# A change to a kernel

A Trainium2 kernel in raw Bass. Each change is traced through the code before it is run; then its result is given, and at the end why.

## The inputs

From the reference program:

~~~python
kernel_name = 'mk_seq_postln_d1_jaxref_r4_91b065'
~~~

The reference program's inputs, by name, type and shape:

~~~text
L0_attn_hidden_states: float32 [8, 1024, 256]
L0_attn_Wq: float32 [256, 256]
L0_attn_bq: float32 [256]
L0_attn_Wk: float32 [256, 256]
L0_attn_bk: float32 [256]
L0_attn_Wv: float32 [256, 256]
L0_attn_bv: float32 [256]
L0_attn_Wo: float32 [256, 256]
L0_attn_bo: float32 [256]
L0_ffn_ln1_g: float32 [256]
L0_ffn_ln1_b: float32 [256]
L0_ffn_w1: float32 [1024, 256]
L0_ffn_b1: float32 [1024]
L0_ffn_ln2_g: float32 [1024]
L0_ffn_ln2_b: float32 [1024]
L0_ffn_w2: float32 [256, 1024]
L0_ffn_b2: float32 [256]
~~~

## The kernel

This version passes the check below. Parts that the changes do not touch are left out, as marked.

~~~python
from contextlib import ExitStack
import concourse.bass as bass
from concourse import mybir
F32 = mybir.dt.float32
F32R = mybir.dt.float32r
ALU = mybir.AluOpType
ACT = mybir.ActivationFunctionType
AX = mybir.AxisListType
P = 128
ATTN_EPS = 1e-6
LN_EPS = 1e-5
SCALE_FLOOR = 1e-5
class Uses:
    def __init__(self, first, bank, banks):
        self.first, self.bank, self.banks, self.k = first, bank, banks, 0
    def take(self):
        k = self.k
        self.k += 1
        return self.first + k, (self.bank + k) % self.banks
class Half:
    def __init__(self, n, lap=0):
        self.n, self.lap, self.par = n, lap, n % 2
    def at(self, per_half, k=0):
        return per_half * self.n + k + 2 * per_half * self.lap
    def ahead(self, d):
        return Half(self.n + d, self.lap)
def block_kernel(nc, x, Wq, bq, Wk, bk, Wv, bv, Wo, bo, ln1_g, ln1_b, w1, b1, ln2_g, ln2_b, w2, b2, out):
    B, S, E = x.shape
    HID = w1.shape[0]
    HEADS = 16
    HD = E // HEADS
    TOK = 512
    NH = B * S // TOK
    NT = TOK // P
    EC = E // P
    HC = HID // P
# ... lines 37 to 42 left out
    for n in range(NH + 1):
        near, late = n < NH - 2, n >= 1
# ... lines 45 to 49 left out
    def t_uses(h):
        return Uses(T_AT[h.n] + 2 * T_PER * h.lap, T_AT[h.n] % 3, 3)
    def m_uses(h):
        return Uses(M_AT[h.n] + 2 * M_PER * h.lap, M_AT[h.n] % 2, 2)
    def f_uses(h):
        return Uses(F_AT[h.n] + 2 * F_PER * h.lap, F_AT[h.n] % 2, 2)
# ... lines 56 to 59 left out
    out_v = out.rearrange("b s e -> (b s) e").rearrange("(n p t) e -> p n t e", p=P, t=NT)
    with ExitStack() as ctx:
        def sb(name, shape, dt=F32):
            return ctx.enter_context(nc.sbuf_tensor(name, shape, dt))
        def sem(name):
            return ctx.enter_context(nc.semaphore(name))
        T = [ctx.enter_context(nc.psum_tensor(f"T{i}", [P, 512], F32)) for i in range(3)]
        M = [ctx.enter_context(nc.psum_tensor(f"M{i}", [P, 512], F32)) for i in range(2)]
        F = [ctx.enter_context(nc.psum_tensor(f"F{i}", [P, 512], F32)) for i in range(2)]
        state = ctx.enter_context(nc.psum_tensor("state", [P, 512], F32))
        ident = sb("ident", [P, P])
# ... lines 71 to 77 stand in the diff
        wkv_lo = sb("wkv_lo", [P, EC, 2 * E], F32R)
        wo_hi = sb("wo_hi", [P, EC, E], F32R)
        wo_lo = sb("wo_lo", [P, EC, E], F32R)
        w1_t = sb("w1_t", [P, EC, HID], F32R)
        w2_t = sb("w2_t", [P, HC, E], F32R)
        VEC = {"bq": (0, EC), "g1": (EC, EC), "c1": (2 * EC, EC), "b1": (3 * EC, HC),
               "g2": (3 * EC + HC, HC), "c2": (3 * EC + 2 * HC, HC)}
        NV = 3 * EC + 3 * HC
# ... lines 86 to 88 left out
        gc2 = sb("gc2", [P, HC, 2])
        gc2_hi = sb("gc2_hi", [P, HC, 2], F32R)
        gc2_lo = sb("gc2_lo", [P, HC, 2], F32R)
        c1_parts = sb("c1_parts", [P, EC, 2], F32R)
        b1_lo = sb("b1_lo", [P, HC])
# ... lines 94 to 99 left out
        b1_all = sb("b1_all", [P, HC])
# ... lines 101 to 108 left out
        step = sb("step", [P, 2])
        x_in = sb("x_in", [P, 2, NT, E])
        xt_hi = sb("xt_hi", [P, EC, TOK], F32R)
        xt_lo = sb("xt_lo", [P, EC, TOK], F32R)
# ... lines 113 to 121 left out
        attn = sb("attn", [P, NT, E])
        at_hi = sb("at_hi", [P, EC, TOK], F32R)
        at_lo = sb("at_lo", [P, EC, TOK], F32R)
# ... lines 125 to 128 left out
        ht_hi, ht_lo = at_hi, at_lo
# ... lines 130 to 133 left out
        y2 = sb("y2", [P, 2, NT, E])
        st1 = sb("st1", [P, NT, 6])
        mv1 = sb("mv1", [P, NT, 2])
        var1 = sb("var1", [P, 2, NT])
        r1 = sb("r1", [P, 2, NT])
        st2 = sb("st2", [P, NT, 2, 6])
        mv2 = sb("mv2", [P, NT, 2])
        var2 = sb("var2", [P, NT])
        minus_mean2 = sb("minus_mean2", [P, NT])
        r2 = sb("r2", [P, NT])
        r2_step = sb("r2_step", [P, NT])
        shift2 = sb("shift2", [P, NT])
        mean_rows = sb("mean_rows", [P, 2, E])
        st3 = sb("st3", [P, NT, 6])
        mv3 = sb("mv3", [P, NT, 2])
        var3 = sb("var3", [P, NT])
        r3 = sb("r3", [P, NT])
# ... lines 151 to 170 left out
        t_filled, t_drained = sem("t_filled"), sem("t_drained")
        m_filled, m_drained = sem("m_filled"), sem("m_drained")
        f_filled = sem("f_filled")
# ... lines 174 to 183 left out
        a_hi_made = sem("a_hi_made")
        x_bo_made = sem("x_bo_made")
        ln1_step = sem("ln1_step")
        r1_made = sem("r1_made")
        x1_made = sem("x1_made")
        x1_e_made = sem("x1_e_made")
        mean_rows_made = sem("mean_rows_made")
        x1_c_made = sem("x1_c_made")
        z_made = sem("z_made")
        h_hi_made = sem("h_hi_made")
        gelu_made = sem("gelu_made")
        g_hi_made = sem("g_hi_made")
        g_lo_made = sem("g_lo_made")
        ln2_step = sem("ln2_step")
        r2_made = sem("r2_made")
# ... lines 199 to 204 stand in the diff
        def f32(ap):
            return ap.bitcast(F32)
        def load_vectors(eng, vectors):
# ... lines 208 to 212 left out
        def _(sp):
            def load_x(h):
                sp.dma_start(x_in[:, h.par], x_v[:, h.at(1)]).then_inc(x_loaded[h.par], 16)
            def load_w(i, w):
                sp.dma_start(w_raw[i][:, 0:EC, :], w.rearrange("(c p) e -> p c e", p=P)).then_inc(w_loaded[i], 16)
# ... lines 218 to 222 left out
            sp.dma_start(bk_row, bk.rearrange("(a e) -> a e", a=1).to_broadcast([2, E])).then_inc(rows_loaded, 16)
            for dst, v in ((bv_all, bv), (bo_all, bo), (b2_all, b2)):
                sp.dma_start(dst[:], v.rearrange("(a e) -> a e", a=1).to_broadcast([P, E])).then_inc(rows_loaded, 16)
# ... lines 226 to 231 left out
            for n in (0, 1):
                sp.wait_ge(t_filled, X_TURNED[n])
                sp.wait_ge(x_bo_made, n + 1)
                load_x(Half(n + 2))
            def half(h):
                if h.n + 4 < NH:
                    sp.wait_ge(t_filled, T_AT[h.n] + 2 * T_PER * h.lap)
                    sp.wait_ge(x_bo_made, h.at(1, 3))
                    load_x(h.ahead(4))
                if h.n >= 2:
                    store(h.ahead(-2))
            def store(h):
                sp.wait_ge(out_made, h.at(NT, NT))
                sp.dma_start(out_v[:, h.at(1)], y2[:, h.par]).then_inc(out_free[h.par], 16)
            half(Half(0))
            half(Half(1))
# ... lines 248 to 259 stand in the diff
            pool.memset(head_mask[:], 1.0).then_inc(setup_made, 1)
            pool.wait_ge(setup_made, 2)
            pool.affine_select(out=ident[:], in_=ident[:], compare_op=ALU.not_equal, fill=1.0, base=0,
# ... lines 263 to 270 left out
            pool.memset(minus_half[:], -0.5).then_inc(setup_made, 1)
# ... lines 272 to 274 left out
            def rows_plus_bo(h):
                pool.wait_ge(x_loaded[h.par], 16 * (h.n // 2 + 1) + 16 * h.lap)
                pool.tensor_tensor(x_bo[:, h.par], x_in[:, h.par], bo_all[:, None, :].to_broadcast([P, NT, E]),
                                   ALU.add).then_inc(x_bo_made, 1)
            pool.wait_ge(rows_loaded, 64)
            rows_plus_bo(Half(0))
            rows_plus_bo(Half(1))
            def carry_wait():
# ... lines 283 to 289 stand in the diff
                pool.tensor_tensor(shift2[:], minus_mean2[:], r2_step[:], ALU.mult).then_inc(r2_made, 1)
            def take_mean2(h):
                for t in range(NT + 1):
                    if t < NT:
                        pool.wait_ge(r2_made, h.at(3, 3))
                        if t >= 2:
                            pool.wait_ge(x1_c_made, h.at(NT, t - 1))
                        pool.tensor_tensor(mean_rows[:, t % 2], c_all[:], shift2[:, t:t + 1].to_broadcast([P, E]),
                                           ALU.mult).then_inc(mean_rows_made, 1)
                    if t >= 1:
                        pool.wait_ge(mean_rows_made, h.at(NT, t))
                        pool.tensor_tensor(x1_e[:, h.par, t - 1], x1_e[:, h.par, t - 1], mean_rows[:, (t - 1) % 2],
                                           ALU.add).then_inc(x1_c_made, 1)
# ... lines 303 to 309 stand in the diff
                pool.tensor_tensor(shift3[:], mean_r3[:], minus_ones[:], ALU.mult).then_inc(r3_made, 1)
            def make_out(h):
                pool.wait_ge(r3_made, h.at(3, 3))
                for t in range(NT):
                    if t == 0:
# ... lines 315 to 337 stand in the diff
                if h.n == 0:
                    pool.wait_ge(consts_made, 2)
# ... lines 340 to 345 stand in the diff
            half(Half(1))
# ... lines 347 to 361 stand in the diff
                u, bank = tu.take()
                after(pe, t_drained, u - 2)
                for at, src in tiles:
                    mm = pe.transpose(T[bank][:, at * P:at * P + P], src, ident[:])
                mm.then_inc(t_filled, 1)
            def turn_x(h, tu):
                pe.wait_ge(x_loaded[h.par], 16 * (h.n // 2 + 1) + 16 * h.lap)
                for c in range(EC):
                    turn(tu, [(t, x_in[:, h.par, t, c * P:c * P + P]) for t in range(NT)])
            def project_q(h, c, fu):
                _, bank = fu.take()
                if h.n >= 3:
                    pe.wait_ge(gelu_made, h.ahead(-3).at(HC, HC - EC + c + 1))
# ... lines 375 to 382 left out
                mm.then_inc(f_filled, 1)
            def project_kv(t, mu):
                u, bank = mu.take()
                after(pe, m_drained, u - 1)
# ... lines 387 to 392 left out
            def sum_state(h, kv_drained):
                if h.par == 0 and h.n >= 2:
                    pe.wait_ge(kv_made, (h.n // 2) * 2 * EC + 2 * EC * h.lap)
                pe.wait_ge(m_drained, kv_drained)
                for t in range(NT):
                    for c in range(EC):
                        first = h.par == 0 and t == 0
                        last = h.par == 1 and t == NT - 1
                        mm = pe.matmul(state[:, c * AW:c * AW + P + 1], k_sb[:, t, c * P:c * P + P],
                                       v_sb[:, t, c, 0:P + 1], start=first and c == 0, stop=last,
                                       skip_group_check=True)
                if h.par == 1:
                    mm.then_inc(state_summed, 1)
            def attend(h, t, tu):
                if t == 0:
                    pe.wait_ge(kv_made, (h.n // 2 + 1) * 2 * EC + 2 * EC * h.lap)
                    pe.wait_ge(q_made, h.at(EC, EC))
                u, bank = tu.take()
                pe.wait_ge(t_drained, u - 2)
                for c in range(EC):
# ... lines 413 to 419 stand in the diff
                for ec in range(EC):
                    for a, w in ((at_hi, wo_hi), (at_lo, wo_hi), (at_hi, wo_lo)):
                        mm = pe.matmul(M[bank][:, 0:E], a[:, ec, t * P:t * P + P], w[:, ec],
                                       start=(k == 0), stop=(k == 3 * EC - 1))
                        k += 1
                mm.then_inc(m_filled, 1)
            def turn_gelu(h, part, t, tu):
                pe.wait_ge(gelu_made, h.at(HC, part * 4 + 4))
                turn(tu, [(i, g[:, part * 4 + i, t * P:t * P + P]) for i in range(4)])
            def feed_1(h, j, fu):
                _, bank = fu.take()
                if j >= EC:
                    pe.wait_ge(gelu_made, h.at(HC, j - 1))
                elif h.n < NH - 2:
                    pe.wait_ge(q_made, h.ahead(2).at(EC, j + 1))
                else:
                    pe.wait_ge(gelu_made, h.ahead(-1).at(HC, HC - EC + j + 1))
                k = 0
                for ec in range(EC):
                    for part in (ht_hi, ht_lo):
                        mm = pe.matmul(F[bank][:], w1_t[:, ec, j * P:j * P + P], part[:, ec],
                                       start=(k == 0), stop=(k == 2 * EC - 1))
                        k += 1
# ... lines 443 to 451 stand in the diff
                mm.then_inc(m_filled, 1)
            pe.wait_ge(setup_made, 10)
            tu, mu, fu = Uses(0, 0, 3), Uses(0, 0, 2), Uses(0, 0, 2)
            def turn_square(i):
                pe.wait_ge(w_loaded[i], 16)
                turn(tu, [(ec * EC + oc, w_raw[i][:, oc, ec * P:ec * P + P]) for ec in range(EC) for oc in range(EC)])
            w1_q = w1_raw.rearrange("p a (b e) -> p (a b) e", e=E)
            w2_q = w2_raw.rearrange("p (c a) e -> p c (a e)", c=EC)
            def turn_w1(ec, tu):
                for q in range(2):
                    turn(tu, [(i, w1_q[:, 4 * q + i, ec * P:ec * P + P]) for i in range(4)])
            def turn_w2(q, tu):
                turn(tu, [(i * EC + dc, w2_q[:, dc, (2 * q + i) * P:(2 * q + i) * P + P])
# ... lines 465 to 472 left out
            pe.wait_ge(t_drained, u - 2)
            pe.transpose(T[bank][:, 0:NV], vec_rows, ident[0:NV, 0:NV]).then_inc(t_filled, 1)
            pe.wait_ge(t_drained, x_turned)
# ... lines 476 to 482 left out
            pe.wait_ge(t_drained, u - 2)
# ... lines 484 to 488 left out
            pe.wait_ge(t_drained, x_turned)
# ... lines 490 to 501 left out
            pe.wait_ge(t_drained, u - 2)
# ... lines 503 to 509 left out
            def w2_times_rows(tu):
                u, bank = tu.take()
                pe.wait_ge(t_drained, u)
# ... lines 513 to 517 left out
            def spread_rows(tu):
                u, bank = tu.take()
                pe.wait_ge(t_drained, u)
# ... lines 521 to 523 left out
            def half(h):
                tu, mu, fu = t_uses(h), m_uses(h), f_uses(h)
                near, late = h.n < NH - 2, h.n >= 1
                if near:
                    pe.wait_ge(t_drained, tu.first - (NT if late else 0))
# ... lines 529 to 535 left out
                attn_drained = tu.first + tu.k
                if near:
                    project_kv(0, mu)
                pe.wait_ge(t_drained, attn_drained)
                for c in range(EC):
                    turn(tu, [(t, attn[:, t, c * P:c * P + P]) for t in range(NT)])
                a_turned = tu.first + tu.k
# ... lines 543 to 550 left out
                pe.wait_ge(t_drained, a_turned)
# ... lines 552 to 558 left out
                if near:
                    for t in range(2, NT):
                        project_kv(t, mu)
                    kv_drained = mu.first + mu.k
                pe.wait_ge(z_made, h.at(NT, NT))
                for c in range(EC):
                    turn(tu, [(t, z[:, t, c * P:c * P + P]) for t in range(NT)])
                h_turned = tu.first + tu.k
# ... lines 567 to 572 left out
                pe.wait_ge(t_drained, h_turned)
                for j in range(HC):
                    feed_1(h, j, fu)
                    if late and j in FEED_2_AFTER:
                        feed_2(h.ahead(-1), 1 + FEED_2_AFTER.index(j), mu)
                    if h.n == 0 and j == 1:
                        spread_rows(tu)
                    if j == 2 and h.n < NH - 3:
                        turn_x(h.ahead(3), tu)
                    if j >= 4:
                        turn_gelu(h, 0, j - 4, tu)
            half(Half(0))
            half(Half(1))
# ... lines 586 to 599 stand in the diff
                for c in range(EC):
                    u, bank = tu.take()
                    act.wait_ge(t_filled, u + 1)
                    act.activation(dst[:, c], T[bank][:], ACT.Identity,
                                   scale=1.0 if scale is None else vcol(scale, c)).then_inc(sem_made, 1)
            def exps_q(h, c, fu):
                u, bank = fu.take()
                act.wait_ge(f_filled, u + 1)
                after(act, q_made, h.ahead(-1).at(EC, c + 1))
                act.activation(exp_q[:, c], F[bank][:], ACT.Relu, scale=-1.0,
                               bias=minus_bq[:, c:c + 1]).then_inc(relu_q_made, 1)
                act.wait_ge(relu_q_made, h.at(EC, c + 1))
                act.activation(exp_q[:, c], exp_q[:, c], ACT.Exp, scale=-1.0).then_inc(exp_q_made, 1)
            def keys_values(h, t, mu):
                u, bank = mu.take()
                act.wait_ge(m_filled, u + 1)
                act.activation(v_sb[:, t, :, 0:P], M[bank][:, E:2 * E].rearrange("p (c m) -> p c m", c=EC),
                               ACT.Identity)
                after(act, m_drained, u - 1)
                act.activation(exp_k[:, t % 2], M[bank][:, 0:E], ACT.Relu, scale=-1.0,
# ... lines 620 to 625 stand in the diff
            tu, mu, fu = Uses(0, 0, 3), Uses(0, 0, 2), Uses(0, 0, 2)
            def weight_hi(dst):
                u, bank = tu.take()
                act.wait_ge(t_filled, u + 1)
                act.activation(dst, T[bank][:].rearrange("p (c e) -> p c e", c=EC),
                               ACT.Identity).then_inc(w_hi_made, 1)
            load_vectors(act, (("bq", bq), ("g1", ln1_g), ("c1", ln1_b)))
# ... lines 633 to 635 left out
            hi_parts(x_hi_made, xt_hi, tu)
# ... lines 637 to 655 left out
            def half(h):
                tu, mu, fu = t_uses(h), m_uses(h), f_uses(h)
                near, late = h.n < NH - 2, h.n >= 1
# ... lines 659 to 662 left out
                if near:
                    exps_q(h.ahead(2), 0, fu)
                    keys_values(h.ahead(2), 0, mu)
                hi_parts(a_hi_made, at_hi, tu)
                for t in range(NT):
                    tu.take()
                if near:
                    keys_values(h.ahead(2), 1, mu)
                    exps_q(h.ahead(2), 1, fu)
# ... lines 672 to 676 left out
                hi_parts(h_hi_made, ht_hi, tu, scale="g1")
                if h.n == 0:
                    for _ in range(2):
# ... lines 680 to 691 stand in the diff
                        hi_parts(x_hi_made, xt_hi, tu)
                make_g_hi(h, HC - 1)
                if h.n < NH - 3:
                    act.activation(table[:, 1:2], ones[:, 0:1], ACT.Exp)
            half(Half(0))
            half(Half(1))
# ... lines 698 to 705 stand in the diff
                for c in range(EC):
                    u, bank = tu.take()
                    dve.wait_ge(sem_made, made + c + 1)
                    if scale is None:
                        ins = dve.tensor_tensor(lo[:, c], T[bank][:], f32(hi[:, c]), ALU.subtract)
                    else:
                        ins = dve.scalar_tensor_tensor(lo[:, c], T[bank][:], vcol(scale, c), f32(hi[:, c]),
                                                       ALU.mult, ALU.subtract)
                    ins.then_inc(t_drained, 1)
            def make_q(h, c, fu):
                _, bank = fu.take()
                dve.wait_ge(exp_q_made, h.at(EC, c + 1))
                dve.scalar_tensor_tensor(q_t[:, h.par, c], F[bank][:], bq_plus_1[:, c:c + 1], exp_q[:, c],
                                         ALU.add, ALU.max).then_inc(q_made, 1)
            def make_k(h, t, mu):
                _, bank = mu.take()
                dve.wait_ge(exp_k_made, h.at(NT, t + 1))
                dve.tensor_tensor(k_sb[:, t], exp_k[:, t % 2], M[bank][:, 0:E], ALU.max).then_inc(m_drained, 1)
            def carry_wait():
                dve.memset(unused[:, 3:4], 0.0)
            def make_kv(h):
# ... lines 727 to 731 left out
                for c in range(EC):
                    dve.scalar_tensor_tensor(kv_raw[:, c], bv_all[:, c * P:c * P + P], k_sum[:, c],
                                             state[:, c * AW:c * AW + P], ALU.mult, ALU.add).then_inc(state_step, 1)
                dve.wait_ge(state_step, 3 * done + 3)
                for c in range(EC):
                    dve.tensor_tensor(kv[:, c, 0:P], kv_raw[:, c], head_mask[:].rearrange("p h m -> p (h m)"),
                                      ALU.mult).then_inc(kv_made, 1)
                    dve.tensor_scalar(kv[:, c, P:AW], head_mask[:, :, 0], k_sum[:, c], None,
                                      ALU.mult).then_inc(kv_made, 1)
            def attn_sums(bank):
                return T[bank][:, 0:EC * AW].rearrange("p (c w) -> p c w", c=EC)
            def make_attn(h, tu, pair):
                tiles = [(t, *tu.take()) for t in (pair, pair + 1)]
                for t, u, bank in tiles:
                    dve.wait_ge(t_filled, u + 1)
                    dve.tensor_scalar(den[:, t].rearrange("p (c h) -> p c h", c=EC), attn_sums(bank)[:, :, P:AW],
                                      ATTN_EPS, None, ALU.add).then_inc(attn_step, 1)
                for i, (t, u, bank) in enumerate(tiles):
                    dve.wait_ge(attn_step, h.at(2 * NT, 2 * pair + 1 + i))
                    dve.reciprocal(inv_den[:, t], den[:, t]).then_inc(attn_step, 1)
                for i, (t, u, bank) in enumerate(tiles):
                    dve.wait_ge(attn_step, h.at(2 * NT, 2 * pair + 3 + i))
                    dve.tensor_tensor(attn[:, t].rearrange("p (c h m) -> p c h m", c=EC, h=HB),
                                      attn_sums(bank)[:, :, 0:P].rearrange("p c (h m) -> p c h m", h=HB),
                                      inv_den[:, t].rearrange("p (c h) -> p c h", c=EC)[:, :, :, None]
                                      .to_broadcast([P, EC, HB, HD]), ALU.mult).then_inc(t_drained, 1)
            def gelu_stats(part, t, tu):
                u, bank = tu.take()
                dve.wait_ge(t_filled, u + 1)
                dve.bn_stats(st2[:, t, part], T[bank][:]).then_inc(t_drained, 1)
            def gelu_moments(h, stats_drained):
                dve.wait_ge(t_drained, stats_drained)
                after(dve, r2_made, h.at(3, 0))
                carry_wait()
                for t in range(NT):
                    dve.bn_aggr(mv2[:, t], st2[:, t].rearrange("p a s -> p (a s)")).then_inc(ln2_step, 1)
                dve.wait_ge(ln2_step, h.at(NT + 2, NT))
                dve.tensor_scalar(var2[:], mv2[:, :, 1], LN_EPS, None, ALU.add).then_inc(ln2_step, 1)
                dve.tensor_scalar(minus_mean2[:], mv2[:, :, 0], -1.0, None, ALU.mult).then_inc(ln2_step, 1)
            def make_y1(h, mu):
                dve.wait_ge(x_bo_made, h.at(1, 1))
                after(dve, x1_made, h.at(NT, 0))
                for t in range(NT + 1):
                    if t < NT:
                        u, bank = mu.take()
                        dve.wait_ge(m_filled, u + 1)
                        dve.tensor_tensor(y1[:, t], M[bank][:, 0:E], x_bo[:, h.par, t], ALU.add).then_inc(m_drained, 1)
                    if t >= 1:
                        dve.wait_ge(m_drained, u if t < NT else u + 1)
                        dve.bn_stats(st1[:, t - 1], y1[:, t - 1]).then_inc(ln1_step, 1)
                dve.wait_ge(ln1_step, h.at(2 * NT + 2, NT))
                carry_wait()
                for t in range(NT):
                    dve.bn_aggr(mv1[:, t], st1[:, t]).then_inc(ln1_step, 1)
                dve.wait_ge(ln1_step, h.at(2 * NT + 2, 2 * NT))
                dve.tensor_scalar(var1[:, 0], mv1[:, :, 1], LN_EPS, None, ALU.add).then_inc(ln1_step, 1)
                dve.tensor_scalar(var1[:, 1], mv1[:, :, 1], 1.0 + LN_EPS, LN_EPS * LN_EPS, ALU.mult,
                                  ALU.add).then_inc(ln1_step, 1)
            def make_z(h):
                if h.n < NH - 2:
                    dve.wait_ge(q_made, h.ahead(2).at(EC, EC))
                dve.wait_ge(r1_made, h.at(4, 1))
                for t in range(NT):
                    dve.tensor_scalar(z[:, t], y1[:, t], mv1[:, t, 0:1], r1[:, 1, t:t + 1], ALU.subtract,
                                      ALU.mult).then_inc(z_made, 1)
            def make_y2(h, t, mu):
                u, bank = mu.take()
                if t == 0:
                    dve.wait_ge(out_free[h.par], 16 * (h.n // 2 + 1) + 16 * h.lap)
                dve.wait_ge(m_filled, u + 1)
# ... lines 802 to 811 stand in the diff
                for t in range(NT):
# ... lines 813 to 818 stand in the diff
                                         ALU.subtract).then_inc(g_lo_made, 1)
            steps = [0]
            def done(ins):
# ... lines 822 to 825 left out
            tu, mu, fu = Uses(0, 0, 3), Uses(0, 0, 2), Uses(0, 0, 2)
            def weight_lo(n, hi, lo):
                u, bank = tu.take()
                dve.wait_ge(w_hi_made, n)
                dve.tensor_tensor(lo, T[bank][:].rearrange("p (c e) -> p c e", c=EC), f32(hi),
                                  ALU.subtract).then_inc(t_drained, 1)
# ... lines 832 to 838 left out
            dve.tensor_copy(vec[:], T[bank][:, 0:NV]).then_inc(t_drained, 1)
            dve.wait_ge(t_drained, u + 1)
# ... lines 841 to 879 left out
            dve.tensor_scalar(mean_abs[:], T[bank][:, 0:2], 1.0 / (E * HID), SCALE_FLOOR, ALU.mult,
                              ALU.max).then_inc(t_drained, 1)
            dve.wait_ge(t_drained, u + 1)
# ... lines 883 to 890 left out
            def clip_w1(ec):
                for q in range(2):
                    u, bank = tu.take()
                    dve.wait_ge(t_filled, u + 1)
                    dve.tensor_scalar(w1_t[:, ec, q * 512:q * 512 + 512], T[bank][:], -1.0, None,
                                      ALU.max).then_inc(t_drained, 1)
            def clip_w2(q, tu):
                u, bank = tu.take()
                dve.wait_ge(t_filled, u + 1)
                dve.tensor_scalar(w2_t[:, 2 * q:2 * q + 2], T[bank][:].rearrange("p (i e) -> p i e", i=2), -1.0, None,
                                  ALU.max).then_inc(t_drained, 1)
# ... lines 902 to 918 left out
            for par in (0, 1):
                dve.memset(unused[:, par:par + 1], 0.0).then_inc(out_free[par], 16)
# ... lines 921 to 928 left out
            dve.scalar_tensor_tensor(b1_all[:], products[:, :, 0], step[:, 0:1], b1_lo[:], ALU.mult,
                                     ALU.add).then_inc(t_drained, 1)
            dve.wait_ge(t_drained, u + 1)
# ... lines 932 to 934 left out
            def make_ce_rows(tu):
                u, bank = tu.take()
                dve.wait_ge(t_filled, u + 1)
                dve.tensor_copy(ce_rows[:], T[bank][0:2, 0:E]).then_inc(t_drained, 1)
            def make_ce(tu):
# ... lines 940 to 945 left out
                dve.memset(unused[:, 2:3], 0.0).then_inc(t_drained, 1)
            def half(h):
                tu, mu, fu = t_uses(h), m_uses(h), f_uses(h)
                near, late = h.n < NH - 2, h.n >= 1
# ... lines 950 to 978 left out
                stats_drained = tu.first + tu.k
# ... lines 980 to 982 left out
                if late:
                    gelu_moments(h.ahead(-1), stats_drained)
# ... lines 985 to 988 left out
                for j in range(HC):
                    if late and j == 0:
                        make_y2(h.ahead(-1), 0, mu)
                    if j >= 4:
                        gelu_stats(0, j - 4, tu)
                    make_g_lo(h, j)
                    if h.n == 0 and j == 1:
                        make_ce(tu)
                    if late and j in FEED_2_AFTER:
                        t = 1 + FEED_2_AFTER.index(j)
                        make_y2(h.ahead(-1), t, mu)
                    if j == 2 and h.n < NH - 3:
                        lo_parts(x_hi_made, h.ahead(3).at(EC), xt_hi, xt_lo, tu)
            half(Half(0))
            half(Half(1))
# ... lines 1004 to 1021 stand in the diff
PREP_TERN1 = 17
PREP_TERN2 = 23
PREP_END = 27
X_TURNED = (3, 9)
# ... lines 1026 to 1032 stand in the diff
def kernel(**inputs):
    import numpy as _np
    import concourse.bacc as _bacc
    from concourse import mybir as _mybir
# ... lines 1037 to 1048 left out
~~~

## The check

Each version is built for the chip and then run in the instruction-level simulator with its race detector on. The run must end, and the outputs must be finite and agree with the reference within bounds. A version can fail by a data race, a semaphore race, a deadlock, NaN or inf, wrong values, a read of memory that it has not written, or a refusal by the build. The simulator fills memory that was never written with NaN and refuses most reads of bytes that still belong to an earlier tile. The race detector takes semaphore waits and drains, with what follows from them, as order. Queue order serves between TensorE's matmuls and transposes, except in the row-tile case below; on another engine it does not order a compute instruction's write after an earlier compute instruction's read, whatever the distance. It also counts as data races, when nothing orders them, two engines on one PSUM bank and 32-partition quadrant, reads included; two matmuls from different row tiles of one tiling mode into one bank and quadrant; and two Pool instructions in which different Q7 cores both read or both write the same 16 partitions, the cores being counted from each operand's start partition. A wait on an engine's compute instruction covers its earlier compute instructions. Most reads of SBUF or PSUM bytes last written under another tensor's name are refused, padding included.

## Change 1, to the kernel above

~~~diff
--- before.py
+++ after.py
@@ -71,7 +71,7 @@
         ones = sb("ones", [P, P])
         ones_r = sb("ones_r", [2, P], F32R)
         head_mask = sb("head_mask", [P, HB, HD])
-        minus_half = sb("minus_half", [P, 2 * NT])
+        minus_half = sb("minus_half", [P, NT])
         wq_hi = sb("wq_hi", [P, EC, E], F32R)
         wq_lo = sb("wq_lo", [P, EC, E], F32R)
         wkv_hi = sb("wkv_hi", [P, EC, 2 * E], F32R)
@@ -199,6 +199,7 @@
         ln3_step = sem("ln3_step")
         r3_made = sem("r3_made")
         out_made = sem("out_made")
+        last_out_made = sem("last_out_made")
         out_free = [sem("out_free_0"), sem("out_free_1")]
         def vcol(name, k):
             return vec[:, VEC[name][0] + k:VEC[name][0] + k + 1]
@@ -248,12 +249,17 @@
             with sp.Fori(0, LAPS) as lap:
                 half(Half(2, lap))
                 half(Half(3, lap))
-            for n in TAIL:
+            for n in PEELED:
                 half(Half(n))
+            store(Half(NH - 4))
+            store(Half(NH - 3))
             store(Half(NH - 2))
-            store(Half(NH - 1))
+            last = Half(NH - 1)
+            for t in (0, 2):
+                sp.wait_ge(last_out_made, t + 2)
+                sp.dma_start(out_v[:, last.n, t:t + 2], y2[:, last.par, t:t + 2]).then_inc(out_free[last.par], 16)
             for par in (0, 1):
-                sp.wait_ge(out_free[par], 16 * (NH // 2 + 1))
+                sp.wait_ge(out_free[par], 16 * (NH // 2 + 1 + par))
         @block.gpsimd
         def _(pool):
             pool.memset(ident[:], 0.0).then_inc(setup_made, 1)
@@ -283,7 +289,7 @@
                 pool.tensor_tensor(pool_unused[:], minus_ones[:, 0:1], minus_ones[:, 0:1], ALU.mult)
             def power2(h):
                 pool.wait_ge(ln2_step, h.at(NT + 2, NT + 2))
-                pool.tensor_tensor(r2[:], var2[:], minus_half[:, 0:NT], ALU.pow).then_inc(r2_made, 1)
+                pool.tensor_tensor(r2[:], var2[:], minus_half[:], ALU.pow).then_inc(r2_made, 1)
                 pool.wait_ge(r2_made, h.at(3, 1))
                 pool.tensor_tensor(r2_step[:], r2[:], step[:, 1:2].to_broadcast([P, NT]), ALU.mult).then_inc(r2_made, 1)
                 pool.wait_ge(r2_made, h.at(3, 2))
@@ -303,7 +309,7 @@
             def power3(h):
                 pool.wait_ge(ln3_step, h.at(2 * NT + 1, 2 * NT + 1))
                 after(pool, out_made, h.at(NT))
-                pool.tensor_tensor(r3[:], var3[:], minus_half[:, 0:NT], ALU.pow).then_inc(r3_made, 1)
+                pool.tensor_tensor(r3[:], var3[:], minus_half[:], ALU.pow).then_inc(r3_made, 1)
                 pool.wait_ge(r3_made, h.at(3, 1))
                 pool.tensor_tensor(mean_r3[:], mv3[:, :, 0], r3[:], ALU.mult).then_inc(r3_made, 1)
                 pool.wait_ge(r3_made, h.at(3, 2))
@@ -315,23 +321,15 @@
                         carry_wait()
                     pool.tensor_scalar(y2[:, h.par, t], y2[:, h.par, t], r3[:, t:t + 1], shift3[:, t:t + 1],
                                        ALU.mult, ALU.add).then_inc(out_made, 1)
-            def half(h):
+            def power1(h):
                 pool.wait_ge(ln1_step, h.at(2 * NT + 2, 2 * NT + 2))
-                pool.tensor_tensor(r1[:, 1], var1[:, 1], minus_half[:, 0:NT], ALU.pow).then_inc(r1_made, 1)
-                pool.tensor_tensor(r1[:, 0], var1[:, 0], minus_half[:, 0:NT], ALU.pow).then_inc(r1_made, 1)
+                pool.tensor_tensor(r1[:, 1], var1[:, 1], minus_half[:], ALU.pow).then_inc(r1_made, 1)
+                pool.tensor_tensor(r1[:, 0], var1[:, 0], minus_half[:], ALU.pow).then_inc(r1_made, 1)
                 pool.wait_ge(r1_made, h.at(4, 2))
                 pool.tensor_tensor(mean_r1[:], mv1[:, :, 0], r1[:, 0], ALU.mult).then_inc(r1_made, 1)
                 pool.wait_ge(r1_made, h.at(4, 3))
                 pool.tensor_tensor(shift1[:], mean_r1[:], minus_ones[:], ALU.mult).then_inc(r1_made, 1)
-                pool.wait_ge(r1_made, h.at(4, 4))
-                if h.n >= 1:
-                    power2(h.ahead(-1))
-                    pool.wait_ge(x1_e_made, h.at(1, 0))
-                    take_mean2(h.ahead(-1))
-                if h.n < NH - 2:
-                    rows_plus_bo(h.ahead(2))
-                if h.n >= 2:
-                    power3(h.ahead(-2))
+            def first_rows(h):
                 for t in range(NT):
                     pool.tensor_scalar(x1_e[:, h.par, t], y1[:, t], r1[:, 0, t:t + 1], shift1[:, t:t + 1],
                                        ALU.mult, ALU.add).then_inc(x1_made, 1)
@@ -340,6 +338,17 @@
                 pool.wait_ge(x1_made, h.at(NT, NT))
                 pool.tensor_tensor(x1_e[:, h.par], x1_e[:, h.par], e_all[:, None, :].to_broadcast([P, NT, E]),
                                    ALU.add).then_inc(x1_e_made, 1)
+            def half(h):
+                power1(h)
+                pool.wait_ge(r1_made, h.at(4, 4))
+                if h.n >= 1:
+                    power2(h.ahead(-1))
+                    pool.wait_ge(x1_e_made, h.at(1, 0))
+                    take_mean2(h.ahead(-1))
+                rows_plus_bo(h.ahead(2))
+                if h.n >= 2:
+                    power3(h.ahead(-2))
+                first_rows(h)
                 if h.n >= 2:
                     make_out(h.ahead(-2))
             half(Half(0))
@@ -347,15 +356,30 @@
             with pool.Fori(0, LAPS) as lap:
                 half(Half(2, lap))
                 half(Half(3, lap))
-            for n in TAIL:
+            for n in PEELED:
                 half(Half(n))
-            power3(Half(NH - 2))
-            power2(Half(NH - 1))
+            a, b = Half(NH - 2), Half(NH - 1)
+            pool.wait_ge(x1_e_made, a.n)
+            power2(a.ahead(-1))
+            take_mean2(a.ahead(-1))
+            power1(a)
+            pool.wait_ge(r1_made, a.at(4, 4))
+            power3(a.ahead(-2))
+            first_rows(a)
+            make_out(a.ahead(-2))
+            power1(b)
+            pool.wait_ge(r1_made, b.at(4, 4))
+            power3(b.ahead(-2))
+            power2(a)
+            take_mean2(a)
+            make_out(b.ahead(-2))
+            first_rows(b)
+            power3(a)
+            make_out(a)
             pool.wait_ge(x1_e_made, NH)
-            take_mean2(Half(NH - 1))
-            make_out(Half(NH - 2))
-            power3(Half(NH - 1))
-            make_out(Half(NH - 1))
+            power2(b)
+            take_mean2(b)
+            power3(b)
         @block.tensor
         def _(pe):
             def turn(tu, tiles):
@@ -413,7 +437,7 @@
                     mm = pe.matmul(T[bank][:, c * AW:c * AW + AW], q_t[:, h.par, c, t * P:t * P + P],
                                    kv[:, c], start=True, stop=True)
                 mm.then_inc(t_filled, 1)
-            def project_o(t, mu):
+            def project_o(t, mu, at_hi=at_hi, at_lo=at_lo):
                 u, bank = mu.take()
                 pe.wait_ge(m_drained, u - 1)
                 k = 0
@@ -443,9 +467,12 @@
                 mm.then_inc(f_filled, 1)
             def feed_2(h, t, mu):
                 u, bank = mu.take()
-                pe.wait_ge(g_lo_made, h.at(HC, HC))
+                if h.n < NH - 1:
+                    pe.wait_ge(g_lo_made, h.at(HC, HC))
                 pe.wait_ge(m_drained, u - 1)
                 for j in range(HC):
+                    if h.n == NH - 1:
+                        pe.wait_ge(g_lo_made, h.at(HC, j + 1))
                     for part in (g_hi, g_lo):
                         mm = pe.matmul(M[bank][:, 0:E], part[:, h.par, j, t * P:t * P + P], w2_t[:, j],
                                        start=(j == 0 and part is g_hi), stop=(j == HC - 1 and part is g_lo))
@@ -586,14 +613,67 @@
             with pe.Fori(0, LAPS) as lap:
                 half(Half(2, lap))
                 half(Half(3, lap))
-            for n in TAIL:
+            for n in PEELED:
                 half(Half(n))
-            tu, mu = t_uses(Half(NH)), m_uses(Half(NH))
-            feed_2(Half(NH - 2), NT - 1, mu)
+            a, b = Half(NH - 2), Half(NH - 1)
+            tu, mu, fu = t_uses(a), m_uses(a), f_uses(a)
+            def turn_attn(tu):
+                pe.wait_ge(t_drained, tu.first + tu.k)
+                for c in range(EC):
+                    turn(tu, [(t, attn[:, t, c * P:c * P + P]) for t in range(NT)])
+                return tu.first + tu.k
+            def turn_z(h, tu):
+                pe.wait_ge(z_made, h.at(NT, NT))
+                for c in range(EC):
+                    turn(tu, [(t, z[:, t, c * P:c * P + P]) for t in range(NT)])
+                return tu.first + tu.k
+            feed_2(a.ahead(-2), NT - 1, mu)
             for t in range(NT):
-                turn_gelu(Half(NH - 1), 1, t, tu)
+                turn_gelu(a.ahead(-1), 1, t, tu)
+            attend(a, 0, tu)
+            attend(a, 1, tu)
+            feed_2(a.ahead(-1), 0, mu)
+            attend(a, 2, tu)
+            attend(a, 3, tu)
+            feed_2(a.ahead(-1), 1, mu)
+            a_turned = turn_attn(tu)
+            feed_2(a.ahead(-1), 2, mu)
+            pe.wait_ge(t_drained, a_turned)
             for t in range(NT):
-                feed_2(Half(NH - 1), t, mu)
+                project_o(t, mu)
+            feed_2(a.ahead(-1), 3, mu)
+            attend(b, 0, tu)
+            attend(b, 1, tu)
+            h_turned = turn_z(a, tu)
+            attend(b, 2, tu)
+            attend(b, 3, tu)
+            b_attended = tu.first + tu.k
+            pe.wait_ge(t_drained, h_turned)
+            for j in range(HC):
+                feed_1(a, j, fu)
+                if j == 1:
+                    a_turned = turn_attn(tu)
+                if j == 3:
+                    pe.wait_ge(t_drained, a_turned)
+                    for t in range(NT):
+                        project_o(t, mu, xt_hi, xt_lo)
+                if j >= 4:
+                    turn_gelu(a, 0, j - 4, tu)
+            h_turned = turn_z(b, tu)
+            for t in range(NT):
+                turn_gelu(a, 1, t, tu)
+            feed_2(a, 0, mu)
+            pe.wait_ge(t_drained, h_turned)
+            for j in range(HC):
+                feed_1(b, j, fu)
+                if 1 <= j <= 3:
+                    feed_2(a, j, mu)
+                if j >= 4:
+                    turn_gelu(b, 0, j - 4, tu)
+            for t in range(NT):
+                turn_gelu(b, 1, t, tu)
+            for t in range(NT):
+                feed_2(b, t, mu)
         @block.scalar
         def _(act):
             def hi_parts(sem_made, dst, tu, scale=None):
@@ -620,6 +700,13 @@
                                bias=ones[:, 0:1]).then_inc(relu_k_made, 1)
                 act.wait_ge(relu_k_made, h.at(NT, t + 1))
                 act.activation(exp_k[:, t % 2], exp_k[:, t % 2], ACT.Exp, scale=-1.0).then_inc(exp_k_made, 1)
+            def make_gelu(h, j, fu):
+                u, bank = fu.take()
+                act.wait_ge(f_filled, u + 1)
+                if h.n >= 1 and j % 4 == 0:
+                    act.wait_ge(g_lo_made, h.ahead(-1).at(HC, j + 4))
+                act.activation(g[:, j], F[bank][:], ACT.Gelu, scale=step[:, 0:1],
+                               bias=b1_all[:, j:j + 1]).then_inc(gelu_made, 1)
             def make_g_hi(h, j):
                 act.wait_ge(gelu_made, h.at(HC, j + 1))
                 act.activation(g_hi[:, h.par, j], g[:, j], ACT.Identity, scale=vcol("g2", j)).then_inc(g_hi_made, 1)
@@ -680,12 +767,7 @@
                         tu.take()
                 act.activation(table[:, 0:1], ones[:, 0:1], ACT.Gelu)
                 for j in range(HC):
-                    u, bank = fu.take()
-                    act.wait_ge(f_filled, u + 1)
-                    if late and j % 4 == 0:
-                        act.wait_ge(g_lo_made, h.ahead(-1).at(HC, j + 4))
-                    act.activation(g[:, j], F[bank][:], ACT.Gelu, scale=step[:, 0:1],
-                                   bias=b1_all[:, j:j + 1]).then_inc(gelu_made, 1)
+                    make_gelu(h, j, fu)
                     if j >= 1:
                         make_g_hi(h, j - 1)
                     if j == 3 and h.n < NH - 3:
@@ -698,8 +780,32 @@
             with act.Fori(0, LAPS) as lap:
                 half(Half(2, lap))
                 half(Half(3, lap))
-            for n in TAIL:
+            for n in PEELED:
                 half(Half(n))
+            a, b = Half(NH - 2), Half(NH - 1)
+            tu, fu = t_uses(a), f_uses(a)
+            def skip(n):
+                for _ in range(n):
+                    tu.take()
+            skip(2 * NT)
+            hi_parts(a_hi_made, at_hi, tu)
+            skip(2)
+            hi_parts(h_hi_made, ht_hi, tu, scale="g1")
+            skip(2)
+            for j in range(HC):
+                make_gelu(a, j, fu)
+                if j >= 1:
+                    make_g_hi(a, j - 1)
+                if j == 1:
+                    hi_parts(a_hi_made, xt_hi, tu)
+            make_g_hi(a, HC - 1)
+            skip(NT)
+            hi_parts(h_hi_made, ht_hi, tu, scale="g1")
+            for j in range(HC):
+                make_gelu(b, j, fu)
+                if j >= 1:
+                    make_g_hi(b, j - 1)
+            make_g_hi(b, HC - 1)
         @block.vector
         def _(dve):
             def lo_parts(sem_made, made, hi, lo, tu, scale=None):
@@ -802,10 +908,9 @@
                 dve.wait_ge(x1_c_made, h.at(NT, t + 1))
                 dve.scalar_tensor_tensor(y2[:, h.par, t], M[bank][:, 0:E], r2_step[:, t:t + 1], x1_e[:, h.par, t],
                                          ALU.mult, ALU.add).then_inc(m_drained, 1)
-            def y2_moments(h, drained):
-                dve.wait_ge(m_drained, drained)
-                for t in range(NT):
-                    dve.bn_stats(st3[:, t], y2[:, h.par, t]).then_inc(ln3_step, 1)
+            def y2_stats(h, t):
+                dve.bn_stats(st3[:, t], y2[:, h.par, t]).then_inc(ln3_step, 1)
+            def y2_variance(h):
                 after(dve, r3_made, h.at(3, 0))
                 dve.wait_ge(ln3_step, h.at(2 * NT + 1, NT))
                 carry_wait()
@@ -813,6 +918,11 @@
                     dve.bn_aggr(mv3[:, t], st3[:, t]).then_inc(ln3_step, 1)
                 dve.wait_ge(ln3_step, h.at(2 * NT + 1, 2 * NT))
                 dve.tensor_scalar(var3[:], mv3[:, :, 1], LN_EPS, None, ALU.add).then_inc(ln3_step, 1)
+            def y2_moments(h, drained):
+                dve.wait_ge(m_drained, drained)
+                for t in range(NT):
+                    y2_stats(h, t)
+                y2_variance(h)
             def make_g_lo(h, j):
                 dve.wait_ge(g_hi_made, h.at(HC, j + 1))
                 dve.scalar_tensor_tensor(g_lo[:, h.par, j], g[:, j], vcol("g2", j), f32(g_hi[:, h.par, j]), ALU.mult,
@@ -1004,18 +1114,64 @@
             with dve.Fori(0, LAPS) as lap:
                 half(Half(2, lap))
                 half(Half(3, lap))
-            for n in TAIL:
+            for n in PEELED:
                 half(Half(n))
-            last = Half(NH - 1)
-            tu, mu = t_uses(Half(NH)), m_uses(Half(NH))
-            make_y2(Half(NH - 2), NT - 1, mu)
-            y2_moments(Half(NH - 2), mu.first + mu.k)
+            a, b = Half(NH - 2), Half(NH - 1)
+            tu, mu = t_uses(a), m_uses(a)
             for t in range(NT):
                 gelu_stats(1, t, tu)
-            gelu_moments(last, tu.first + tu.k)
+            make_y2(a.ahead(-2), NT - 1, mu)
+            gelu_moments(a.ahead(-1), tu.first + tu.k)
+            make_attn(a, tu, 0)
+            make_attn(a, tu, 2)
+            make_y2(a.ahead(-1), 0, mu)
+            lo_parts(a_hi_made, a.at(EC), at_hi, at_lo, tu)
+            make_y2(a.ahead(-1), 1, mu)
+            make_y2(a.ahead(-1), 2, mu)
+            make_y1(a, mu)
+            make_attn(b, tu, 0)
+            make_z(a)
+            make_y2(a.ahead(-1), 3, mu)
+            lo_parts(h_hi_made, a.at(EC), ht_hi, ht_lo, tu, scale="g1")
+            make_attn(b, tu, 2)
+            y2_moments(a.ahead(-2), mu.first + mu.k)
+            for j in range(HC):
+                if j == 2:
+                    lo_parts(a_hi_made, b.at(EC), xt_hi, xt_lo, tu)
+                if j == 3:
+                    make_y1(b, mu)
+                if j == 6:
+                    y2_moments(a.ahead(-1), mu.first + mu.k)
+                if j >= 4:
+                    gelu_stats(0, j - 4, tu)
+                make_g_lo(a, j)
+                if j == 4:
+                    make_z(b)
+            lo_parts(h_hi_made, b.at(EC), ht_hi, ht_lo, tu, scale="g1")
             for t in range(NT):
-                make_y2(last, t, mu)
-            y2_moments(last, mu.first + mu.k)
+                gelu_stats(1, t, tu)
+            gelu_moments(a, tu.first + tu.k)
+            for j in range(HC):
+                if 2 <= j <= 5:
+                    make_y2(a, j - 2, mu)
+                if j >= 4:
+                    gelu_stats(0, j - 4, tu)
+                make_g_lo(b, j)
+            y2_moments(a, mu.first + mu.k)
+            for t in range(NT):
+                gelu_stats(1, t, tu)
+            gelu_moments(b, tu.first + tu.k)
+            for t in range(NT):
+                make_y2(b, t, mu)
+                dve.wait_ge(m_drained, mu.first + mu.k)
+                if t == 0:
+                    dve.wait_ge(r3_made, b.at(3, 0))
+                y2_stats(b, t)
+            y2_variance(b)
+            dve.wait_ge(r3_made, b.at(3, 1))
+            for t in range(NT):
+                dve.tensor_scalar(y2[:, b.par, t], y2[:, b.par, t], mv3[:, t, 0:1], r3[:, t:t + 1], ALU.subtract,
+                                  ALU.mult).then_inc(last_out_made, 1)
 PREP_VEC = 5
 PREP_BK = 9
 PREP_ABS = 13
@@ -1026,7 +1182,7 @@
 ROUND = 1.5 * 2 ** 23
 FEED_2_AFTER = (1, 3)
 LAPS = 5
-TAIL = (12, 13, 14, 15)
+PEELED = (12, 13)
 _INS = ['L0_attn_hidden_states', 'L0_attn_Wq', 'L0_attn_bq', 'L0_attn_Wk', 'L0_attn_bk', 'L0_attn_Wv', 'L0_attn_bv',
         'L0_attn_Wo', 'L0_attn_bo', 'L0_ffn_ln1_g', 'L0_ffn_ln1_b', 'L0_ffn_w1', 'L0_ffn_b1', 'L0_ffn_ln2_g',
         'L0_ffn_ln2_b', 'L0_ffn_w2', 'L0_ffn_b2']
~~~

### Trace

1. The hunks in order.
 - `minus_half` shrinks from `2 * NT` to `NT` columns.
 - A semaphore `last_out_made` is added.
 - SP: halves 12 and 13 stay peeled; stores of 12, 13 and 14 follow, then the last half in two DMAs. The final wait on `out_free[1]` rises by 16.
 - Pool: `half` is split into `power1` and `first_rows`; a hand-ordered tail covers 14 and 15.
 - PE: `project_o` takes its operands as arguments, `feed_2` waits per `j` for the last half, and the tail touches T, M, F, `at_*` and `xt_*`.
 - ACT: `make_gelu` is factored out and a tail is written.
 - DVE: `y2_moments` is split, a tail is written, and DVE normalises the last half.
 - `TAIL` becomes `PEELED = (12, 13)`.

2. Sizes: E = 256 follows from the bank split `E:2*E`, with EC = 2, NT = 4, HC = 8 and NH = 16. Every printed use of `minus_half` is a [P, 4] `pow`, and its memset covers the whole tensor. Space shrinks.

3. Do the three engines agree on T uses? Relative to `T_AT[14]`, PE issues:
 - gelu(13) part 1: 0-3; attend a: 4-7; attn a: 8-9
 - attend b: 10-11; z a: 12-13; attend b: 14-15; attn b: 16-17
 - gelu(14) part 0: 18-21; z b: 22-23; gelu(14) part 1: 24-27; gelu(15): 28-35

 ACT runs `skip(2 * NT)`, takes 8-9, skips 2, takes 12-13, skips 2, takes 16-17, `skip(NT)`, then takes 22-23. DVE takes 0-3, 4-7, 8-9, 10-11, 12-13, 14-15, 16-17, 18-21, 22-23, 24-27, 28-31 and 32-35. All three match. The wait `u - 2` has use u-3 drained, which is what three banks need.

4. M uses on PE: y2(12,3) is 0; y2(13,0..2) are 1-3; `project_o` a is 4-7; y2(13,3) is 8; `project_o` b is 9-12; y2(14) is 13-16; y2(15) is 17-20. DVE has `make_y2(a.ahead(-2), NT - 1)` 0, then 1, 2, 3, `make_y1(a)` 4-7, 8, `make_y1(b)` 9-12, 13-16 and 17-20. They match. F holds eight uses for a and then eight for b. `feed_1(b, 0)` waits for gelu_made 14*8+7 = 119, so gelu 6 of a, the last reader of that bank, is done.

5. Can the `feed_2(a, j)` calls inside the b loop deadlock? At j = 2, `feed_2(a, 2)` is M use 15 and needs use 13 drained. DVE drains 13 at its j = 2, after `make_g_lo(b, 1)`, which needs g_hi 1. ACT makes that after gelu 2, and so after `feed_1(b, 2)`, already issued. At j = 3, use 16 needs use 14, drained after `make_g_lo(b, 2)`, which needs `feed_1(b, 3)`, also issued. No cycle.

6. The a loop: at j = 1 PE turns attn b after 16 T drains, supplied by `make_attn(b, tu, 2)` before DVE's loop. At j = 3 PE waits for 18 drains. DVE reaches `lo_parts` at j = 2 after g_lo 1, which needs gelu 2 and `feed_1(a, 2)`. ACT's `hi_parts` at j = 1 needs only the turn after `feed_1(a, 1)`. `make_y1(b)` then drains uses 9-12 while PE fills them; PE had no need of g_lo 3. Closed.

7. Does Pool's order close a cycle? `power1(a)` follows `make_y1(a)`. `power3` of 12 needs `y2_moments` of 12, placed by DVE before its loop. `first_rows(a)` brings x1_made to 60, which `make_y1(b)` awaits. `power1(b)` then feeds `make_z(b)`. `power3` of 13 needs `y2_moments` of 13 at DVE j = 6, which needs r3_made 39 from `power3` of 12. `power2(a)` needs `gelu_moments(a)`, later on DVE and needing nothing later from Pool. `make_y2(a, 0)` needs `take_mean2(a)` and store 12; `make_out` of 12 precedes both. No cycle.

8. Question: `take_mean2(a)` has no `x1_e_made` wait of 15. Is its read of `x1_e[:, 0]` ordered? The Trainium skill's GPSIMD page warns that consecutive Pool instructions are no barrier. But Pool waits `r1_made, b.at(4, 4)` = 64, raised by its own compute instruction after `first_rows(a)`, and such a wait covers that engine's earlier compute instructions. The r2_made waits repeat it. For b, `x1_e_made, NH` is explicit.

9. Overwrites on Pool and DVE.
 - `power1(b)` overwrites r1 and shift1, read by `first_rows(a)`: `make_y1(b)` awaits x1_made 60 before its ln1_step, which Pool awaits.
 - `make_z(a)` reads y1 and r1 before `make_y1(b)`: `lo_parts` of h_hi for a waits through ACT and PE on z_made.
 - `first_rows(b)` overwrites `x1_e[:, 1]`, read by `make_y2(13, ·)`: these precede `make_y1(b)` on DVE, whose ln1_step Pool awaits.
 - r2_step: each `gelu_moments` stands after all four `make_y2` of the previous half.
 - attn: `make_attn(b, tu, 0)` follows `lo_parts` of a, whose a_hi_made comes after PE turned attn.

10. `xt_hi`/`xt_lo` as attn b parts: the last earlier readers are the projections of x(15) in half 13, older on PE. ACT writes after t_filled of use 16, a later PE instruction, and TensorE matmuls complete in program order by the Trainium skill's tensor page. `project_o` reads the same tensor names after 18 drains. `at_hi` is overwritten for z b only after `turn_z(b)`, behind `feed_1(a)`. `g` is rewritten for b after both parts of gelu(14) were turned and after g_lo counts 4 and 8.

11. kv and q for 15: `attend(b, ...)` awaits q_made 32 and kv_made 32. Half 13 is near (13 < 14), so q and kv for 15 are projected there. The call of `make_kv` is in left-out lines; the printed tail calls none, so the verdict takes it that it stands in half 13.

12. The last half: `y2_variance(b)` awaits r3_made 45, so Pool has finished reading mv3 and var3. ln3_step NT covers the `bn_stats` reads before y2 is overwritten; ln3_step 2*NT covers mv3. `r3_made, b.at(3, 1)` = 46 is the new r3. Pool's later mean_r3 only reads. The final operands are fp32 [P, 1] scalars from partition 0, as in `make_z`. SP awaits last_out_made 2 and 4.

13. out_free[1]: 16 from the memset, seven stores of halves 1 to 13 make 128, which `make_y2(b, 0)` awaits. Two more DMAs give 160 = 16 * (8 + 1 + 1). out_free[0] ends at 144. The last two DMAs start only after that 128 wait, so they cannot meet it.

14. Weighing: no fault stands. The riskiest new access is `take_mean2(a)` reading x1_e without its own wait, closed by `pool.wait_ge(r1_made, b.at(4, 4))`. What remains is the unseen place of `make_kv` and unseen aliases of z. The forecast is a pass.

Verdict before the run: it passes the check (chance of passing: 83 in 100).

### Result

The version passed the check.

## Why change 1 passed

A near version failed with a data race:

~~~text
RaceCondition: Single-core race (core 0)
WRITE(r2_step) without proper synchronization with prior op READ(r2_step) which is DVE instruction #1216, but this WRITE is only synchronized with DVE instructions through #1215.
[cut]
~~~

From that version to this one:

~~~diff
--- before.py
+++ after.py
@@ -368,7 +368,7 @@
             first_rows(a)
             make_out(a.ahead(-2))
-            power3(b.ahead(-2))
             power1(b)
             pool.wait_ge(r1_made, b.at(4, 4))
+            power3(b.ahead(-2))
             power2(a)
             take_mean2(a)
@@ -628,7 +628,7 @@
                     turn(tu, [(t, z[:, t, c * P:c * P + P]) for t in range(NT)])
                 return tu.first + tu.k
+            feed_2(a.ahead(-2), NT - 1, mu)
             for t in range(NT):
                 turn_gelu(a.ahead(-1), 1, t, tu)
-            feed_2(a.ahead(-2), NT - 1, mu)
             attend(a, 0, tu)
             attend(a, 1, tu)
@@ -1121,6 +1121,6 @@
             for t in range(NT):
                 gelu_stats(1, t, tu)
+            make_y2(a.ahead(-2), NT - 1, mu)
             gelu_moments(a.ahead(-1), tu.first + tu.k)
-            make_y2(a.ahead(-2), NT - 1, mu)
             make_attn(a, tu, 0)
             make_attn(a, tu, 2)
@@ -1140,11 +1140,11 @@
                     lo_parts(a_hi_made, b.at(EC), xt_hi, xt_lo, tu)
                 if j == 3:
+                    make_y1(b, mu)
+                if j == 6:
                     y2_moments(a.ahead(-1), mu.first + mu.k)
-                if j == 4:
-                    make_y1(b, mu)
                 if j >= 4:
                     gelu_stats(0, j - 4, tu)
                 make_g_lo(a, j)
-                if j == 5:
+                if j == 4:
                     make_z(b)
             lo_parts(h_hi_made, b.at(EC), ht_hi, ht_lo, tu, scale="g1")
~~~

The easiest place to break is `r2_step`, one buffer that Pool rewrites each half and `make_y2` reads on DVE. Inside `power2` the only wait on DVE is `pool.wait_ge(ln2_step, h.at(NT + 2, NT + 2))`, which for half 13 is 84, raised by `gelu_moments`; no earlier printed Pool wait covers `make_y2` of tile 3 of half 12. The check's rule is that a wait on an engine's compute instruction covers its earlier compute instructions, and nothing later. So `gelu_moments` of 13 must stand behind all four `make_y2` of 12.

In this version `make_y2(a.ahead(-2), NT - 1, mu)` precedes `gelu_moments(a.ahead(-1), tu.first + tu.k)`. The later pairs hold too: `make_y2` of 13 before `gelu_moments(a)`, and of 14 before `gelu_moments(b)`; there the `ln3_step` wait of the `power3` that Pool runs before `power2` orders them as well.

The near version had those two lines the other way round. Its message reports a write of `r2_step` ordered only through DVE #1215 while #1216 reads it. Likely #1215 is the last `ln2_step` instruction of `gelu_moments` and #1216 the `scalar_tensor_tensor` of `make_y2(12, 3)`; the message names neither. The other moved lines do not remove that pair. On a chip, half 12's last tile could then be scaled with half 13's `r2_step` (not run).

The trace in hindsight. The forecast was right. Step 9 decided it: "each `gelu_moments` stands after all four `make_y2` of the previous half" is the order the near version lacked, though the step did not name the `ln2_step` wait that uses it, and step 14 ranked another access riskier. Step 11 rested on the left-out call of `make_kv`, and step 10 partly on left-out lines of the halves for the last readers of `xt_hi` and `xt_lo`. The pass settles both for the simulator.

To carry over. When a hand-ordered tail moves a reader of a single-buffered value, check that the reader still precedes, on its own engine, the increment which the next writer of that buffer waits for.
